# A change to a kernel

A Trainium2 kernel in raw Bass. Each change is traced through the code before it is run; then its result is given, and at the end why.

## The inputs

From the reference program:

~~~python
kernel_name = 'mk_adj_preln_d2_adj_r2_48e021'
~~~

The reference program's inputs, by name, type and shape:

~~~text
x: float32 [16, 512, 384]
adj: bool [16, 512, 512]
L0_gnn_Wq: float32 [384, 384]
L0_gnn_bq: float32 [384]
L0_gnn_Wk: float32 [384, 384]
L0_gnn_bk: float32 [384]
L0_gnn_Wv: float32 [384, 384]
L0_gnn_bv: float32 [384]
L0_gnn_Wf: float32 [384, 384]
L0_gnn_bf: float32 [384]
L1_gnn_W: float32 [12, 384, 32]
L1_gnn_b: float32 [32]
L1_gnn_w_src: float32 [12, 32, 1]
L1_gnn_w_dst: float32 [12, 32, 1]
L1_gnn_H_w: float32 [384, 384]
L1_gnn_H_b: float32 [384]
~~~

## The kernel

This version passes the check below. Parts that the changes do not touch are left out, as marked.

~~~python
from contextlib import ExitStack
import numpy as np
import concourse.bass as bass
from concourse import mybir
F32 = mybir.dt.float32
F32R = mybir.dt.float32r
BF16 = mybir.dt.bfloat16
U8 = mybir.dt.uint8
ALU = mybir.AluOpType
ACT = mybir.ActivationFunctionType
AX_X = mybir.AxisListType.X
START = 1
B, N, D = 16, 512, 384
P = 128
TT = N // P
FC = D // P
NH0, DH0 = 6, 64
NPAIR = NH0 // 2
NH1, DH1 = 12, 32
HG = P // DH1
NG = NH1 // HG
EPS = 1e-5
NEG = 9000000000000000.0
SCALE = 1.0 / DH0 ** 0.5
LEAKY = 0.2
DROW = 32
ROWS = DROW + NH1
def named(name, n):
    return [(name, i) for i in range(n)]
OPEN = named("norm1", TT) + [("q", 0), ("k", 0), ("q", 1), ("k", 1), ("v", 0), ("v", 1)]
OWN = ([("q", 2), ("k", 2)] + named("adj", TT) + named("out", TT)
       + [("norm2", 0), ("norm2", 1), ("gate", 0), ("norm2", 2), ("norm2", 3)] + named("feat", FC)
       + named("tok", TT) + [("gate", 1), ("uq", 0), ("gate", 2), ("gate", 3)])
FIRST = OPEN + [("v", 2), ("v", 3)]
TURN = OWN + OPEN + named("fin", TT) + [("v", 2), ("v", 3)]
LAST = OWN + named("fin", TT)
assert FIRST[-2:] == TURN[-2:]
assert len(FIRST) % 2 == 0 and len(TURN) % 2 == 0
def place(g, *name):
    last = isinstance(g, int) and g == B - 1
    if name not in FIRST:
        at, turns = (LAST if last else TURN).index(name), g
    elif isinstance(g, int) and g == 0:
        at, turns = FIRST.index(name) - len(FIRST), 0
    else:
        at, turns = TURN.index(name), g - 1
    at += len(FIRST)
    return at % 2, turns * (len(TURN) // 2) + at // 2, turns * len(TURN) + at
def build(nc, x, adj, wq, wk, wv, wf, w1, hw, bc, bf, hb, wsd, ident, pick_in, out):
    with ExitStack() as ctx:
        def sb(name, shape, dt=F32):
            return ctx.enter_context(nc.sbuf_tensor(name, shape, dt))
        def sem(name):
            return ctx.enter_context(nc.semaphore(name))
# ... lines 55 to 59 left out
        ident_b = sb("ident_b", [P, P], BF16)
        pick = sb("pick", [P, NH1], F32R)
        bias_c = sb("bias_c", [P, 3 * NPAIR + 1])
        bias_f, bias_h = (sb(n, [P, D]) for n in ("bias_f", "bias_h"))
# ... lines 64 to 82 left out
        v_tok = sb("v_tok", [P, TT, D])
# ... lines 84 to 95 left out
        rden = sb("rden", [P, 2, NG, HG])
        KB = 256
        arena = sb("arena", [P, 50 * KB])
        def view(start_kb, *shape):
            n = int(np.prod(shape))
            v = arena[:, int(start_kb * KB):int(start_kb * KB) + n]
            if len(shape) == 1:
                return v
            names_ = "abc"[:len(shape)]
            return v.rearrange("p (%s) -> p %s" % (" ".join(names_), " ".join(names_)),
                               **{c: s for c, s in zip(names_, shape)})
# ... lines 107 to 117 left out
        denT = view(42, N)
# ... lines 119 to 124 left out
        def bank(name):
            return ctx.enter_context(nc.psum_tensor(name, [P, N], F32))
# ... lines 127 to 129 left out
        acc = [bank("acc0"), bank("acc1")]
# ... lines 131 to 168 left out
        logits_used = sem("logits_used")
        dstat_step = sem("dstat_step")
        rows_ready = sem("rows_ready")
        rlo_ready = sem("rlo_ready")
        r_spread = sem("r_spread")
        hu_ready = sem("hu_ready")
        relu_ready = sem("relu_ready")
        max_ready = sem("max_ready")
        edge_ready = sem("edge_ready")
        last_edge_ready = sem("last_edge_ready")
        agg_done = sem("agg_done")
        num_drained = sem("num_drained")
        rden_ready = sem("rden_ready")
        pos_ready = sem("pos_ready")
        elu_exp = sem("elu_exp")
        diff_ready = sem("diff_ready")
        gated = sem("gated")
        out_ready = sem("out_ready")
        waits_passed = {e.engine: sem(f"waits_passed{i}")
                        for i, e in enumerate((nc.sync, nc.gpsimd, nc.vector, nc.tensor))}
        NCONST = 6 + 6
        def bank_of(g, *name):
            return work[place(g, *name)[0]]
        def mark_drained(ins, g, *name):
            ins.then_inc(work_drained[place(g, *name)[0]], 1)
        def drained(eng, g, *name):
            bank, before, _ = place(g, *name)
            eng.wait_ge(work_drained[bank], START + before + 1)
        def work_free(eng, g, *name):
            bank, before, _ = place(g, *name)
            eng.wait_ge(work_drained[bank], START + before)
        def prime(eng, *sems):
            for s in sems:
                eng.sem_inc(s, START)
        def settle(eng):
            eng.sem_inc(waits_passed[eng.engine], 1)
        def filled(eng, g, *name):
            eng.wait_ge(work_full, place(g, *name)[2] + 1)
        HI = 2 * TT + NPAIR
        STEPS = NG * TT
# ... lines 209 to 218 left out
            def load_x(b):
                sp.dma_start(x_in[:], x[b].rearrange("(t p) d -> p t d", p=P)).then_inc(x_loaded, 16)
            def load_adj(b):
                sp.dma_start(adj_u8[:], adj[b].rearrange("(t p) n -> p t n", p=P)).then_inc(adj_loaded, 16)
            def load_res(b):
                sp.dma_start(xres[:], x[b].rearrange("(t p) d -> p t d", p=P)).then_inc(res_loaded, 16)
            def store(b):
                for t in range(TT):
                    sp.wait_ge(out_ready, START + b * TT + t + 1)
                    settle(sp)
                    sp.dma_start(out[b, t * P:(t + 1) * P, :], xres[:, t]).then_inc(out_stored, 16)
# ... lines 230 to 246 left out
        def _(pool):
# ... lines 248 to 252 left out
            def make_mask(g):
                pool.wait_ge(adj_loaded, 16 * g + 16)
                settle(pool)
                for t in range(TT):
                    ins = nc.gpsimd.tensor_scalar(mask[:, t], adj_u8[:, t], -NEG, NEG, ALU.mult, ALU.add)
                ins.then_inc(mask_ready, 1)
            def normalise(g, h):
                pool.wait_ge(rinv_ready, START + g * NH0 + h + 1)
                settle(pool)
                for t in range(TT):
                    pr = probs[h % 3][:, t]
                    nc.gpsimd.tensor_scalar(pr, pr, rinv[:, h, t:t + 1], 1.0,
                                            ALU.mult, ALU.mult).then_inc(probs_ready, 1)
            def root(g, k):
                for t in range(TT):
                    pool.wait_ge(var_ready, (2 * g + k) * TT + t + 1)
                    s = slice(t, t + 1)
                    nc.gpsimd.tensor_tensor(rstd[:, s], var[:, s], mhalf[:, s], ALU.pow).then_inc(rstd_ready, 1)
            def norm1(g):
                for t in range(TT):
                    pool.wait_ge(shift_ready, 2 * g * TT + t + 1)
                    settle(pool)
                    nc.gpsimd.tensor_scalar(x_in[:, t], x_in[:, t], rstd[:, t:t + 1], shift[:, t:t + 1],
                                            ALU.mult, ALU.add).then_inc(xn_ready, 1)
# ... lines 277 to 289 left out
            def make_gate(b, t):
                pool.wait_ge(tanh_ready, b * TT + t + 1)
                settle(pool)
                nc.gpsimd.tensor_scalar(gate[:, t], gate[:, t], 0.5, 0.5, ALU.mult, ALU.add).then_inc(gate_ready, 1)
            def times_u(b, c):
                if c == 0:
                    drained(pool, b, "uq", 0)
                drained(pool, b, "tok", c)
                h = h_tok[:, c].rearrange("p (a e) -> p a e", a=NH1)
                nc.gpsimd.tensor_tensor(h, h, uqT[:, c, 0:NH1].unsqueeze(2).to_broadcast([P, NH1, DH1]),
                                        ALU.mult).then_inc(hu_ready, 1)
            def last_edge(b, n):
                pool.wait_ge(max_ready, b * STEPS + n + 1)
                if n >= 2:
                    pool.wait_ge(agg_done, b * STEPS + n - 1)
                nc.gpsimd.tensor_tensor(edge[:, (n * HG + HG - 1) % 8], t_ring[:, n % 2], adjT[:, n % TT],
                                        ALU.mult).then_inc(last_edge_ready, 1)
            def add_out(b, t):
                n = b * TT + t
                pool.wait_ge(diff_ready, START + n + 1)
                pool.wait_ge(out_ready, START + n)
                nc.gpsimd.tensor_tensor(fin_g[:], fin_q[:, t], gate[:, t], ALU.mult).then_inc(gated, 1)
                pool.wait_ge(gated, START + n + 1)
                nc.gpsimd.tensor_tensor(xres[:, t], fin_g[:], xres[:, t], ALU.add).then_inc(out_ready, 1)
            def graph(b, more):
                normalise(b, 1)
                normalise(b, 2)
# ... lines 317 to 364 left out
        def _(act):
            prime(act, num_drained, pT_ready[1])
            act.wait_ge(consts_in, 16 * NCONST)
            for n, s in zip(names, stage):
                nc.scalar.activation(w_hi[n][:], s, ACT.Copy, scale=-SCALE if n == "wq" else 1.0).then_inc(split_hi, 1)
            act.wait_ge(setup_done, 1)
            def norm2(b, t):
                act.wait_ge(shift_ready, (2 * b + 1) * TT + t + 1)
                nc.scalar.activation(hn[:, t], xres[:, t], ACT.Relu,
                                     bias=shift[:, t:t + 1], scale=rstd[:, t:t + 1]).then_inc(hn_ready, 1)
            def turned_high(g, name, t):
                filled(act, g, name, t)
                nc.scalar.activation(hT_hi[:, :, t * P:(t + 1) * P],
                                     bank_of(g, name, t)[:, 0:D].rearrange("p (c n) -> p c n", c=FC),
                                     ACT.Relu).then_inc(hi_ready, 1)
            def qk_hi(g, p, name):
                s, col = p % 2, "qk".index(name) * NPAIR + p
                filled(act, g, name, p)
                ps = bank_of(g, name, p)
                for i in range(2):
                    lo, hi = i * DH0, (i + 1) * DH0
                    ins = nc.scalar.activation((qs if name == "q" else kh)[lo:hi, s, i], ps[lo:hi], ACT.Identity,
                                               bias=bias_c[lo:hi, col:col + 1])
                ins.then_inc(qk_high, 1)
            def value(g, t):
                filled(act, g, "v", t)
                mark_drained(nc.scalar.activation(v_tok[:, t], bank_of(g, "v", t)[:, 0:D], ACT.Copy), g, "v", t)
            def exps(g, h, tiles=range(TT)):
                for t in tiles:
                    i = h * TT + t
                    act.wait_ge(smax_ready, START + g * NH0 * TT + i + 1)
                    if t == 0 and h >= 3:
                        act.wait_ge(turn_full, (g * NH0 + h - 2) * TT)
                    if t == 0 and h == 2:
                        act.wait_ge(diff_ready, START + g * TT)
                    if t == 0:
                        act.wait_ge(rinv_ready, START + g * NH0)
                    nc.scalar.activation(probs[h % 3][:, t], sm[:, i % 2], ACT.Exp, scale=-1.0,
                                         bias=nmax[:, h, t:t + 1],
                                         accum_out=rsum[:, h, t:t + 1]).then_inc(exp_ready, 1)
            def pT_copy(b, h, c):
                if h == 1 and c == 1:
                    act.wait_ge(gated, START + b * TT)
                if h in (2, 3) and c == 1:
                    act.wait_ge(ctx_full, b * NPAIR + 1)
                act.wait_ge(turn_full, (b * NH0 + h) * TT + c + 1)
                nc.scalar.activation((pT_early if h < 4 else pT_late)[h % 2][:, c], turn[1][:],
                                     ACT.Copy).then_inc(pT_ready[1], 1)
            def ctx_high(b, p):
                act.wait_ge(ctx_full, b * NPAIR + p + 1)
                nc.scalar.activation(ctx_hi[:, p], acc[p % 2][:], ACT.Identity,
                                     bias=bias_c[:, 2 * NPAIR + p:2 * NPAIR + p + 1]).then_inc(hi_ready, 1)
            def adj_copy(b, c):
                filled(act, b, "adj", c)
                act.wait_ge(edge_ready, START + b * STEPS * (HG - 1))
                act.wait_ge(last_edge_ready, START + b * STEPS)
                mark_drained(nc.scalar.activation(adjT[:, c], bank_of(b, "adj", c)[:, 0:N // 2].bitcast(BF16),
                                                  ACT.Relu, scale=-1.0, bias=1.0), b, "adj", c)
            def elu(b, t):
                act.wait_ge(pos_ready, b * TT + t + 1)
                nc.scalar.activation(fin_f[:, t % 2], fin_f[:, t % 2], ACT.Exp).then_inc(elu_exp, 1)
            def tanh_gate(b, t):
                drained(act, b, "gate", t)
                nc.scalar.activation(gate[:, t], gate[:, t], ACT.Tanh, scale=0.5).then_inc(tanh_ready, 1)
            def maxima(b, n):
                g, c = n // TT, n % TT
                h = g * HG + HG - 1
                if c == 0:
                    act.wait_ge(r_spread, b * NH1 + h + 1)
                act.wait_ge(last_edge_ready, START + b * STEPS + max(n - 1, 0))
                nc.scalar.activation(t_ring[:, n % 2], rbank[HG - 1][:], ACT.Relu, bias=nqT[:, c, h:h + 1]
                                     ).then_inc(relu_ready, 1)
                act.wait_ge(relu_ready, b * STEPS + n + 1)
                nc.scalar.activation(t_ring[:, n % 2], t_ring[:, n % 2], ACT.Identity,
                                     bias=uqT[:, c, DROW + h:DROW + h + 1]).then_inc(max_ready, 1)
            def sums_copy(b, g):
                act.wait_ge(agg_done, b * STEPS + (g + 1) * TT)
                nc.scalar.activation(numT[:, g], acc[0][:], ACT.Copy).then_inc(num_drained, 1)
            def graph(b, more):
                def turn_and_exps(h):
                    pT_copy(b, h, 1)
                    exps(b, h + 2, (0, 1))
                    pT_copy(b, h, 3)
                    exps(b, h + 2, (2, 3))
# ... lines 449 to 464 left out
                for t in range(TT):
                    if t + 1 < TT:
                        norm2(b, t + 1)
                    turned_high(b, "norm2", t)
                tanh_gate(b, 0)
                for c in range(FC):
                    filled(act, b, "feat", c)
                    ps = bank_of(b, "feat", c)
                    nc.scalar.activation(th[:, c], ps[:], ACT.Tanh).then_inc(th_ready, 1)
                    mark_drained(nc.scalar.activation(feat[:, c], ps[:], ACT.Identity,
                                                      bias=bias_c[:, 3 * NPAIR:3 * NPAIR + 1]), b, "feat", c)
                for t in range(TT):
                    filled(act, b, "tok", t)
                    mark_drained(nc.scalar.activation(h_tok[:, t], bank_of(b, "tok", t)[:, 0:D], ACT.Copy),
                                 b, "tok", t)
                act.wait_ge(dstat_step, b * 5 + 5)
                nc.scalar.activation(uq_rows[0:NH1], dd_rows[DROW:ROWS], ACT.Exp)
                nc.scalar.activation(uq_rows[DROW:ROWS], dd_rows[DROW:ROWS], ACT.Exp,
                                     scale=LEAKY - 1.0).then_inc(rows_ready, 1)
                act.wait_ge(logits_used, b + 1)
                nc.scalar.activation(r_full, x_rows, ACT.Exp, scale=1.0 - LEAKY)
                nc.scalar.activation(r_rows[0:NH1], x_rows, ACT.Exp, scale=1.0 - LEAKY).then_inc(rows_ready, 1)
                tanh_gate(b, 1)
                drained(act, b, "uq", 0)
                for n in range(STEPS):
                    maxima(b, n)
                    if n == 0:
                        tanh_gate(b, 2)
                    if n == 1:
                        tanh_gate(b, 3)
                    if more and n in (1, 2):
                        for t in (2 * n - 2, 2 * n - 1):
                            turned_high(b + 1, "norm1", t)
                    if more and n in (5, 6, 7, 8):
                        qk_hi(b + 1, (n - 5) // 2, "kq"[n % 2])
                    if more and n == 9:
                        value(b + 1, 0)
                    if n % TT == 0 and n > 0:
                        sums_copy(b, n // TT - 1)
                if more:
                    act.wait_ge(agg_done, b * STEPS + STEPS - 1)
                    exps(b + 1, 0, (0,))
                sums_copy(b, NG - 1)
                nc.scalar.activation(denT, acc[1][:], ACT.Copy).then_inc(num_drained, 1)
                if more:
                    exps(b + 1, 0, (1, 2))
                for t in range(TT):
                    elu(b, t)
                    if more:
                        i = t + 3
                        exps(b + 1, i // TT, (i % TT,))
                if more:
                    value(b + 1, 2)
                    value(b + 1, 3)
                    exps(b + 1, 1, (3,))
            for t in range(TT):
                turned_high(0, "norm1", t)
            for p in range(2):
                qk_hi(0, p, "q")
                qk_hi(0, p, "k")
            value(0, 0)
            value(0, 2)
            value(0, 3)
            exps(0, 0)
            exps(0, 1)
            with act.Fori(0, B - 1) as b:
                graph(b, True)
            graph(B - 1, False)
        @block.vector
        def _(dve):
            prime(dve, diff_ready, smax_ready, edge_ready, rinv_ready, pT_ready[0], *work_drained)
            nc.vector.memset(r_rows[:].bitcast(F32), 0.0)
            nc.vector.memset(kl[:].bitcast(F32), 0.0)
            dve.wait_ge(consts_in, 16 * NCONST)
            nc.vector.tensor_copy(ident_b[:], ident_f[:])
# ... lines 540 to 547 left out
            def tile_stats(g, k, t):
                nc.vector.bn_stats(stats[:, t], (xres if k else x_in)[:, t]).then_inc(stat_ready, 1)
            def mean(g, k, t):
                dve.wait_ge(stat_ready, (2 * g + k) * TT + t + 1)
                settle(dve)
                nc.vector.bn_aggr(mv[:, t], stats[:, t]).then_inc(mean_ready, 1)
            def variance(g, k, t):
                dve.wait_ge(mean_ready, (2 * g + k) * TT + t + 1)
                nc.vector.tensor_scalar(var[:, t:t + 1], mv[:, t, 1:2], EPS, None, ALU.add).then_inc(var_ready, 1)
            def shifts(g, k, t):
                dve.wait_ge(rstd_ready, (2 * g + k) * TT + t + 1)
                nc.vector.scalar_tensor_tensor(out=shift[:, t:t + 1], in0=mv[:, t, 0:1], scalar=-1.0,
                                               in1=rstd[:, t:t + 1], op0=ALU.mult, op1=ALU.mult
                                               ).then_inc(shift_ready, 1)
            def turned_low(g, k, name, t):
                dve.wait_ge(hi_ready, g * HI + k * (TT + NPAIR) + t + 1)
                s = slice(t * P, (t + 1) * P)
                mark_drained(nc.vector.scalar_tensor_tensor(
                    out=hT_lo[:, :, s], in0=bank_of(g, name, t)[:, 0:D].rearrange("p (c n) -> p c n", c=FC),
                    scalar=0.0, in1=hT_hi[:, :, s].bitcast(F32), op0=ALU.max, op1=ALU.subtract), g, name, t)
            def qk_low(g, p, name):
                s, w = p % 2, "qk".index(name)
                col = w * NPAIR + p
                dve.wait_ge(qk_high, (g * NPAIR + p) * 2 + w + 1)
                ps = bank_of(g, name, p)
                for i in range(2):
                    lo, hi = i * DH0, (i + 1) * DH0
                    o = (1 - i) * DH0
                    dst = qs[o:o + DH0, s, i] if w == 0 else kl[lo:hi, s, i]
                    ins = nc.vector.scalar_tensor_tensor(out=dst, in0=ps[lo:hi], scalar=bias_c[lo:hi, col:col + 1],
                                                         in1=(qs, kh)[w][lo:hi, s, i].bitcast(F32),
                                                         op0=ALU.add, op1=ALU.subtract)
                mark_drained(ins, g, name, p)
            def value(g, t):
                filled(dve, g, "v", t)
                mark_drained(nc.vector.tensor_copy(v_tok[:, t], bank_of(g, "v", t)[:, 0:D]), g, "v", t)
            def maxima(g, h, tiles=range(TT)):
                for t in tiles:
                    i = h * TT + t
                    dve.wait_ge(score_full, g * NH0 * TT + i + 1)
                    if i >= 2:
                        dve.wait_ge(exp_ready, g * NH0 * TT + i - 1)
                    settle(dve)
                    nc.vector.tensor_tensor_reduce(sm[:, i % 2], score[i % 2][:], mask[:, t], 1.0, 3.0e38,
                                                   ALU.add, ALU.min, nmax[:, h, t:t + 1]).then_inc(smax_ready, 1)
            def inverse(g, h):
                dve.wait_ge(exp_ready, (g * NH0 + h + 1) * TT)
                nc.vector.reciprocal(rinv[:, h], rsum[:, h]).then_inc(rinv_ready, 1)
            def pT_copy(b, h, c):
                if h == 1 and c == 0:
                    dve.wait_ge(gated, START + b * TT)
                if h in (2, 3) and c == 0:
                    dve.wait_ge(ctx_full, b * NPAIR + 1)
                dve.wait_ge(turn_full, (b * NH0 + h) * TT + c + 1)
                nc.vector.tensor_copy((pT_early if h < 4 else pT_late)[h % 2][:, c],
                                      turn[0][:]).then_inc(pT_ready[0], 1)
            def ctx_low(b, p):
                dve.wait_ge(hi_ready, b * HI + TT + p + 1)
                nc.vector.scalar_tensor_tensor(out=ctx_lo[:, p], in0=acc[p % 2][:],
                                               scalar=bias_c[:, 2 * NPAIR + p:2 * NPAIR + p + 1],
                                               in1=ctx_hi[:, p].bitcast(F32),
                                               op0=ALU.add, op1=ALU.subtract).then_inc(ctx_ready, 1)
            def residual(b, t):
                filled(dve, b, "out", t)
                mark_drained(nc.vector.tensor_tensor(xres[:, t], bank_of(b, "out", t)[:, 0:D], xres[:, t], ALU.add),
                             b, "out", t)
            def gate_sum(b, t):
                filled(dve, b, "gate", t)
                mark_drained(nc.vector.tensor_tensor(gate[:, t], bank_of(b, "gate", t)[:, 0:D], bias_h[:], ALU.add),
                             b, "gate", t)
            def edges(b, n):
                g, c = n // TT, n % TT
                for j in range(HG - 1):
                    if c == 0:
                        dve.wait_ge(r_spread, b * NH1 + g * HG + j + 1)
                    if j == 0 and n >= 2:
                        dve.wait_ge(agg_done, b * STEPS + n - 1)
                    q = DROW + g * HG + j
                    nc.vector.scalar_tensor_tensor(out=edge[:, (n * HG + j) % 8], in0=rbank[j][:],
                                                   scalar=uqT[:, c, q:q + 1], in1=adjT[:, c],
                                                   op0=ALU.max, op1=ALU.mult).then_inc(edge_ready, 1)
            def divide(b, t):
                n = b * TT + t
                filled(dve, b, "fin", t)
                ps = bank_of(b, "fin", t)
                nc.vector.reciprocal(rden[:, t % 2], ps[:, D:N].rearrange("p (j s) -> p s j", j=HG)[:, 0:NG]
                                     ).then_inc(rden_ready, 1)
                dve.wait_ge(rden_ready, n + 1)
                mark_drained(nc.vector.tensor_tensor(
                    fin_f[:, t % 2].rearrange("p (a e) -> p a e", a=NH1),
                    ps[:, 0:D].rearrange("p (a e) -> p a e", a=NH1),
                    rden[:, t % 2].rearrange("p g j -> p (g j)").unsqueeze(2).to_broadcast([P, NH1, DH1]),
                    ALU.mult), b, "fin", t)
                drained(dve, b, "fin", t)
                dve.wait_ge(gated, START + b * TT)
                nc.vector.scalar_tensor_tensor(out=fin_q[:, t], in0=fin_f[:, t % 2], scalar=0.0, in1=hn[:, t],
                                               op0=ALU.max, op1=ALU.subtract).then_inc(pos_ready, 1)
            def difference(b, t):
                dve.wait_ge(elu_exp, b * TT + t + 1)
                nc.vector.scalar_tensor_tensor(out=fin_q[:, t], in0=fin_f[:, t % 2], scalar=1.0,
                                               in1=fin_q[:, t], op0=ALU.min, op1=ALU.add).then_inc(diff_ready, 1)
            def graph(b, more):
                def turn_and_maxima(h, after_copy=None, between=lambda: None):
                    pT_copy(b, h, 0)
                    if after_copy is not None:
                        inverse(b, after_copy)
                    maxima(b, h + 2, (0, 1))
                    between()
                    pT_copy(b, h, 2)
                    maxima(b, h + 2, (2, 3))
                turn_and_maxima(0, after_copy=1)
                turn_and_maxima(1, after_copy=2, between=lambda: qk_low(b, 2, "q"))
                qk_low(b, 2, "k")
                inverse(b, 3)
                ctx_low(b, 0)
                turn_and_maxima(2)
                turn_and_maxima(3, after_copy=4)
                pT_copy(b, 4, 0)
                inverse(b, 5)
                pT_copy(b, 4, 2)
                pT_copy(b, 5, 0)
# ... lines 669 to 682 left out
                drained(dve, b, "out", 2)
                tile_stats(b, 1, 2)
                shifts(b, 1, 0)
                mean(b, 1, 2)
                variance(b, 1, 2)
                residual(b, 3)
                shifts(b, 1, 1)
                drained(dve, b, "out", 3)
                tile_stats(b, 1, 3)
                turned_low(b, 1, "norm2", 0)
                mean(b, 1, 3)
                variance(b, 1, 3)
                shifts(b, 1, 2)
                turned_low(b, 1, "norm2", 1)
                shifts(b, 1, 3)
                gate_sum(b, 0)
                turned_low(b, 1, "norm2", 2)
                turned_low(b, 1, "norm2", 3)
                if more:
                    dve.wait_ge(x_loaded, 16 * b + 32)
                    for step in (tile_stats, mean, variance, shifts):
                        for t in range(TT):
                            step(b + 1, 0, t)
                s0 = b * 5
                dve.wait_ge(logits_full, b + 1)
                rows = acc[1]
                nc.vector.tensor_reduce(dstat[DROW:ROWS, 0:1], rows[DROW:ROWS], AX_X, ALU.max).then_inc(dstat_step, 1)
                nc.vector.tensor_reduce(dstat[DROW:ROWS, 1:2], rows[DROW:ROWS], AX_X, ALU.min).then_inc(dstat_step, 1)
# ... lines 711 to 713 left out
                dve.wait_ge(dstat_step, s0 + 3)
                nc.vector.tensor_copy(dstat[0:NH1, 0:2], dstat[DROW:ROWS, 0:2]).then_inc(dstat_step, 1)
                nc.vector.tensor_scalar(dd_rows[DROW:ROWS], rows[DROW:ROWS], dstat[DROW:ROWS, 0:1], None,
                                        ALU.subtract).then_inc(dstat_step, 1)
                dve.wait_ge(dstat_step, s0 + 5)
                nc.vector.tensor_scalar(x_rows, rows[0:NH1], dstat[0:NH1, 0:1], dstat[0:NH1, 1:2],
                                        ALU.add, ALU.min).then_inc(logits_used, 1)
                gate_sum(b, 1)
                filled(dve, b, "uq", 0)
                uq_ps = bank_of(b, "uq", 0)[:, 0:TT * ROWS].rearrange("p (c r) -> p c r", c=TT)
                nc.vector.tensor_scalar(nqT[:], uq_ps[:, :, DROW:ROWS], -1.0, None, ALU.mult)
                for g in range(NG):
                    nc.vector.tensor_copy(u_den[:, :, g, :, g], uq_ps[:, :, g * HG:(g + 1) * HG])
                mark_drained(nc.vector.tensor_copy(uqT[:], uq_ps), b, "uq", 0)
                dve.wait_ge(rows_ready, 2 * b + 2)
                nc.vector.tensor_tensor(r_rows[DROW:ROWS], r_full, r_rows[0:NH1].bitcast(F32),
                                        ALU.subtract).then_inc(rlo_ready, 1)
                gate_sum(b, 2)
                drained(dve, b, "uq", 0)
                for n in range(STEPS):
                    edges(b, n)
                    if n == 0:
                        gate_sum(b, 3)
                    if not more:
                        continue
                    if n in (1, 2):
                        for t in (2 * n - 2, 2 * n - 1):
                            turned_low(b + 1, 0, "norm1", t)
                    if n in (5, 6, 7, 8):
                        qk_low(b + 1, (n - 5) // 2, "kq"[n % 2])
                    if n == 10:
                        value(b + 1, 1)
                if more:
                    dve.wait_ge(mask_ready, b + 2)
                    maxima(b + 1, 0, (0, 1, 2))
                dve.wait_ge(gate_ready, (b + 1) * TT)
                dve.wait_ge(h2p_ready, (b + 1) * TT)
                divide(b, 0)
                for t in range(1, TT):
                    if more:
                        maxima(b + 1, (t + 2) // TT, ((t + 2) % TT,))
                        if t == 2:
                            inverse(b + 1, 0)
                    divide(b, t)
                    difference(b, t - 1)
                if more:
                    maxima(b + 1, 1, (2,))
                difference(b, TT - 1)
                if more:
                    maxima(b + 1, 1, (3,))
            dve.wait_ge(x_loaded, 16)
            for step in (tile_stats, mean, variance, shifts):
                for t in range(TT):
                    step(0, 0, t)
            for t in range(TT):
                turned_low(0, 0, "norm1", t)
            for p in range(2):
                qk_low(0, p, "q")
                qk_low(0, p, "k")
            value(0, 1)
            dve.wait_ge(mask_ready, 1)
            maxima(0, 0)
            maxima(0, 1, [0])
            inverse(0, 0)
            maxima(0, 1, range(1, TT))
            with dve.Fori(0, B - 1) as b:
                graph(b, True)
            graph(B - 1, False)
        @block.tensor
        def _(pe):
            pe.wait_ge(setup_done, 1)
            def three(ps, l_hi, l_lo, r_hi, r_lo, chunks=range(FC)):
                for c in chunks:
                    for i, (l, r) in enumerate(((l_hi, r_hi), (l_hi, r_lo), (l_lo, r_hi))):
                        ins = nc.tensor.matmul(ps, l(c), r(c), start=(c == 0 and i == 0),
                                               stop=(c == FC - 1 and i == 2))
                return ins
            def cols(t, lo, hi=None):
                return lambda c: t[:, c, lo:lo + P]
            def whole(t):
                return lambda c: t[:, c, :]
            def turn_norm(g, k, name, t):
                work_free(pe, g, name, t)
                pe.wait_ge((xn_ready, hn_ready)[k], g * TT + t + 1)
                for c in range(FC):
                    ins = nc.tensor.transpose(bank_of(g, name, t)[:, c * P:(c + 1) * P],
                                              (x_in, hn)[k][:, t, c * P:(c + 1) * P], ident_f[:])
                ins.then_inc(work_full, 1)
            def by_feature(g, name, w, c):
                work_free(pe, g, name, c)
                three(bank_of(g, name, c)[:], cols(w_hi[w], c * P), cols(w_lo[w], c * P), whole(hT_hi),
                      whole(hT_lo)).then_inc(work_full, 1)
            def by_node(g, name, l_hi, l_lo, w, t, chunks=range(FC)):
                if 0 in chunks:
                    work_free(pe, g, name, t)
                ins = three(bank_of(g, name, t)[:, 0:D], cols(l_hi, t * P), cols(l_lo, t * P), whole(w_hi[w]),
                            whole(w_lo[w]), chunks)
                if FC - 1 in chunks:
                    ins.then_inc(work_full, 1)
            def hT_ready(g, name):
                drained(pe, g, name, TT - 2)
                drained(pe, g, name, TT - 1)
            def query_key(g, p, name):
                by_feature(g, name, "w" + name, p)
            def values(g, t):
                by_node(g, "v", hT_hi, hT_lo, "wv", t)
            def scores(g, h, tiles=range(TT)):
                s, i = (h // 2) % 2, h % 2
                for t in tiles:
                    n = h * TT + t
                    if i == 0 and t == 0:
                        drained(pe, g, "q", h // 2)
                        drained(pe, g, "k", h // 2)
                        pe.wait_ge(k_twice, (g * NPAIR + h // 2 + 1) * 2)
                    if n < 2:
                        if not isinstance(g, int):
                            pe.wait_ge(edge_ready, START + g * STEPS * (HG - 1) - 2 + n)
                    else:
                        pe.wait_ge(smax_ready, START + g * NH0 * TT + n - 1)
                    q = qs[:, s, i, t * P:(t + 1) * P]
                    nc.tensor.matmul(score[n % 2][:], q, kh[:, s, i], start=True, stop=False)
                    nc.tensor.matmul(score[n % 2][:], q, kl[:, s, i], start=False, stop=True).then_inc(score_full, 1)
            def turn_probs(b, h, c):
                for t in range(TT):
                    if c == 0:
                        pe.wait_ge(probs_ready, b * NH0 * TT + h * TT + t + 1)
                    if t == 0:
                        pe.wait_ge(pT_ready[c % 2], START + b * NH0 * 2 + (h * TT + c) // 2)
                    ins = nc.tensor.transpose(turn[c % 2][:, t * P:(t + 1) * P], probs[h % 3][:, t, c * P:(c + 1) * P],
                                              ident_f[:])
                ins.then_inc(turn_full, 1)
            def context(b, p, c):
                if p == 0 and c == 0:
                    pe.wait_ge(num_drained, START + b * (NG + 1))
                    drained(pe, b, "v", TT - 2)
                    drained(pe, b, "v", TT - 1)
                if p == 2 and c == 0:
                    pe.wait_ge(ctx_ready, b * NPAIR + 1)
                pe.wait_ge(pT_ready[c % 2], START + b * NH0 * 2 + (2 * p + 1) * 2 + c // 2 + 1)
                for i in range(2):
                    f = (2 * p + i) * DH0
                    ins = nc.tensor.matmul(acc[p % 2][i * DH0:(i + 1) * DH0], v_tok[:, c, f:f + DH0],
                                           (pT_late if p == 2 else pT_early)[i][:, c],
                                           start=(c == 0), stop=(c == TT - 1))
                if c == TT - 1:
                    ins.then_inc(ctx_full, 1)
            def turn_adj(b, c):
                work_free(pe, b, "adj", c)
                for t in range(TT):
                    ins = nc.tensor.transpose(bank_of(b, "adj", c)[:, t * P // 2:(t + 1) * P // 2].bitcast(BF16),
                                              mask[:, t, c * P:(c + 1) * P], ident_b[:])
                ins.then_inc(work_full, 1)
            def gate_product(b, t):
                by_node(b, "gate", hT_hi, hT_lo, "hw", t)
            def logits(b, c):
                pe.wait_ge(th_ready, b * FC + c + 1)
                ins = nc.tensor.matmul(acc[1][0:ROWS], wsd_f[:, c], th[:, c], start=(c == 0), stop=(c == FC - 1))
                if c == FC - 1:
                    ins.then_inc(logits_full, 1)
            def turn_feat(b, t):
                work_free(pe, b, "tok", t)
                for c in range(FC):
                    ins = nc.tensor.transpose(bank_of(b, "tok", t)[:, c * P:(c + 1) * P],
                                              feat[:, c, t * P:(t + 1) * P], ident_f[:])
                ins.then_inc(work_full, 1)
            def spread(b, g, j):
                if g > 0:
                    if j < HG - 1:
                        pe.wait_ge(edge_ready, START + b * STEPS * (HG - 1) + (g * TT - 1) * (HG - 1) + j + 1)
                    else:
                        pe.wait_ge(relu_ready, b * STEPS + g * TT)
                h = g * HG + j
                nc.tensor.matmul(rbank[j][:], pick[:, h:h + 1].to_broadcast([P, P]), r_rows[:], start=True,
                                 stop=True).then_inc(r_spread, 1)
            def aggregate(b, n):
                g, c = n // TT, n % TT
                pe.wait_ge(edge_ready, START + b * STEPS * (HG - 1) + (n + 1) * (HG - 1))
                pe.wait_ge(last_edge_ready, START + b * STEPS + n + 1)
                if g == 0:
                    pe.wait_ge(hu_ready, b * TT + c + 1)
                if c == 0 and g > 0:
                    pe.wait_ge(num_drained, START + b * (NG + 1) + g)
                for j in range(HG):
                    f = (g * HG + j) * DH1
                    nc.tensor.matmul(acc[0][j * DH1:(j + 1) * DH1], h_tok[:, c, f:f + DH1],
                                     edge[:, (n * HG + j) % 8], start=(c == 0), stop=(c == TT - 1),
                                     skip_group_check=True)
                for j in range(HG):
                    ins = nc.tensor.matmul(acc[1][j * DH1:(j + 1) * DH1], u_den[:, c, g, j],
                                           edge[:, (n * HG + j) % 8], start=(n == 0),
                                           stop=(n == STEPS - 1), skip_group_check=True)
                ins.then_inc(agg_done, 1)
            def turn_sums(b, t):
                if t == 0:
                    pe.wait_ge(num_drained, START + (b + 1) * (NG + 1))
                work_free(pe, b, "fin", t)
                ps = bank_of(b, "fin", t)
                for g in range(NG):
                    nc.tensor.transpose(ps[:, g * P:(g + 1) * P], numT[:, g, t * P:(t + 1) * P], ident_f[:])
                nc.tensor.transpose(ps[:, D:N], denT[:, t * P:(t + 1) * P], ident_f[:]).then_inc(work_full, 1)
            def graph(b, more):
                def turn_and_scores(h):
                    for c in range(TT):
                        turn_probs(b, h, c)
                        scores(b, h + 2, (c,))
                turn_and_scores(0)
                query_key(b, 2, "q")
# ... lines 921 to 945 left out
                for t in (2, 3):
                    by_node(b, "out", ctx_hi, ctx_lo, "wf", t)
                turn_norm(b, 1, "norm2", 0)
                turn_norm(b, 1, "norm2", 1)
                drained(pe, b, "norm2", 0)
# ... lines 951 to 968 left out
                for c in range(TT):
                    ins = nc.tensor.transpose(bank_of(b, "uq", 0)[:, c * ROWS:(c + 1) * ROWS],
                                              uq_rows[:, c * P:(c + 1) * P], ident_f[0:ROWS, 0:ROWS])
                ins.then_inc(work_full, 1)
                gate_product(b, 2)
                pe.wait_ge(rlo_ready, b + 1)
                for j in range(HG):
                    spread(b, 0, j)
                gate_product(b, 3)
                for n in range(STEPS):
                    if more and n == STEPS - 1:
                        scores(b + 1, 0, (0, 1))
                    aggregate(b, n)
                    if n % TT == TT - 2 and n < STEPS - 2:
                        for j in range(HG):
                            spread(b, n // TT + 1, j)
                    if not more:
                        continue
                    if n in (0, 1):
                        for t in (2 * n, 2 * n + 1):
                            turn_norm(b + 1, 0, "norm1", t)
                    if n == 3:
                        hT_ready(b + 1, "norm1")
                    if n in (3, 4, 5, 6):
                        query_key(b + 1, (n - 3) // 2, "kq"[n % 2])
                    if n in (7, 8):
                        values(b + 1, n - 7)
                if more:
                    scores(b + 1, 0, (2,))
                for t in range(TT):
                    turn_sums(b, t)
                    if more:
                        scores(b + 1, (t + 3) // TT, ((t + 3) % TT,))
                if more:
                    values(b + 1, 2)
                    values(b + 1, 3)
                    scores(b + 1, 1, (3,))
            for t in range(TT):
                turn_norm(0, 0, "norm1", t)
            hT_ready(0, "norm1")
            for p in range(2):
                query_key(0, p, "q")
                query_key(0, p, "k")
            for t in range(TT):
                values(0, t)
            scores(0, 0)
            scores(0, 1)
# ... lines 1016 to 1018 left out
def host_layout(a):
    def rep(v):
        return np.ascontiguousarray(np.broadcast_to(v, (P, D)))
    wsd = np.zeros((D, ROWS), np.float32)
    for h in range(NH1):
        wsd[h * DH1:(h + 1) * DH1, h] = a["L1_gnn_w_src"][h, :, 0]
        wsd[h * DH1:(h + 1) * DH1, DROW + h] = a["L1_gnn_w_dst"][h, :, 0]
    pick = np.zeros((P, NH1), np.float32)
    for h in range(NH1):
        pick[h, h] = 1.0
        pick[DROW + h, h] = 1.0
    return {
# ... lines 1031 to 1033 left out
        "bc": np.concatenate([a["L0_gnn_b" + n].reshape(FC, P).T for n in "qkv"]
                             + [np.tile(a["L1_gnn_b"], HG)[:, None]], axis=1),
# ... lines 1036 to 1040 left out
def kernel(**inputs):
# ... lines 1042 to 1046 left out
    for name, v in arrays.items():
        v = np.ascontiguousarray(v)
        feed["in_" + name] = v
        aps[name] = nc.dram_tensor("in_" + name, v.shape, mybir.dt.from_np(v.dtype), kind="ExternalInput").ap()
    out = nc.dram_tensor("out_x", (B, N, D), F32, kind="ExternalOutput").ap()
# ... lines 1052 to 1055 left out
~~~

## The check

Each version is built for the chip and then run in the instruction-level simulator with its race detector on. The run must end, and the outputs must be finite and agree with the reference within bounds. A version can fail by a data race, a semaphore race, a deadlock, NaN or inf, wrong values, a read of memory that it has not written, or a refusal by the build. The simulator fills memory that was never written with NaN and refuses most reads of bytes that still belong to an earlier tile. The race detector takes semaphore waits and drains, with what follows from them, as order. Queue order serves between TensorE's matmuls and transposes, except in the row-tile case below; on another engine it does not order a compute instruction's write after an earlier compute instruction's read, whatever the distance. It also counts as data races, when nothing orders them, two engines on one PSUM bank and 32-partition quadrant, reads included; two matmuls from different row tiles of one tiling mode into one bank and quadrant; and two Pool instructions in which different Q7 cores both read or both write the same 16 partitions, the cores being counted from each operand's start partition. A wait on an engine's compute instruction covers its earlier compute instructions. Most reads of SBUF or PSUM bytes last written under another tensor's name are refused, padding included.

## Change 1, to the kernel above

~~~diff
--- before.py
+++ after.py
@@ -27,12 +27,12 @@
 ROWS = DROW + NH1
 def named(name, n):
     return [(name, i) for i in range(n)]
-OPEN = named("norm1", TT) + [("q", 0), ("k", 0), ("q", 1), ("k", 1), ("v", 0), ("v", 1)]
+OPEN = named("norm1", TT) + [("q", 0), ("k", 0), ("q", 1), ("k", 1), ("v", 0)]
 OWN = ([("q", 2), ("k", 2)] + named("adj", TT) + named("out", TT)
        + [("norm2", 0), ("norm2", 1), ("gate", 0), ("norm2", 2), ("norm2", 3)] + named("feat", FC)
        + named("tok", TT) + [("gate", 1), ("uq", 0), ("gate", 2), ("gate", 3)])
-FIRST = OPEN + [("v", 2), ("v", 3)]
-TURN = OWN + OPEN + named("fin", TT) + [("v", 2), ("v", 3)]
+FIRST = OPEN + [("v", 1), ("v", 2), ("v", 3)]
+TURN = OWN + OPEN + named("fin", TT) + [("v", 1), ("v", 2), ("v", 3)]
 LAST = OWN + named("fin", TT)
 assert FIRST[-2:] == TURN[-2:]
 assert len(FIRST) % 2 == 0 and len(TURN) % 2 == 0
@@ -178,6 +178,7 @@
         last_edge_ready = sem("last_edge_ready")
         agg_done = sem("agg_done")
         num_drained = sem("num_drained")
+        den_drained = sem("den_drained")
         rden_ready = sem("rden_ready")
         pos_ready = sem("pos_ready")
         elu_exp = sem("elu_exp")
@@ -505,11 +506,12 @@
                     act.wait_ge(agg_done, b * STEPS + STEPS - 1)
                     exps(b + 1, 0, (0,))
                 sums_copy(b, NG - 1)
-                nc.scalar.activation(denT, acc[1][:], ACT.Copy).then_inc(num_drained, 1)
                 if more:
                     exps(b + 1, 0, (1, 2))
                 for t in range(TT):
                     elu(b, t)
+                    if more and t == TT - 1:
+                        value(b + 1, 1)
                     if more:
                         i = t + 3
                         exps(b + 1, i // TT, (i % TT,))
@@ -522,9 +524,8 @@
             for p in range(2):
                 qk_hi(0, p, "q")
                 qk_hi(0, p, "k")
-            value(0, 0)
-            value(0, 2)
-            value(0, 3)
+            for t in range(TT):
+                value(0, t)
             exps(0, 0)
             exps(0, 1)
             with act.Fori(0, B - 1) as b:
@@ -578,9 +579,6 @@
                                                          in1=(qs, kh)[w][lo:hi, s, i].bitcast(F32),
                                                          op0=ALU.add, op1=ALU.subtract)
                 mark_drained(ins, g, name, p)
-            def value(g, t):
-                filled(dve, g, "v", t)
-                mark_drained(nc.vector.tensor_copy(v_tok[:, t], bank_of(g, "v", t)[:, 0:D]), g, "v", t)
             def maxima(g, h, tiles=range(TT)):
                 for t in tiles:
                     i = h * TT + t
@@ -626,18 +624,18 @@
                     nc.vector.scalar_tensor_tensor(out=edge[:, (n * HG + j) % 8], in0=rbank[j][:],
                                                    scalar=uqT[:, c, q:q + 1], in1=adjT[:, c],
                                                    op0=ALU.max, op1=ALU.mult).then_inc(edge_ready, 1)
+            def inverse_den(b, t):
+                filled(dve, b, "fin", t)
+                nc.vector.reciprocal(rden[:, t % 2], bank_of(b, "fin", t)[:, D:N].rearrange("p (j s) -> p s j", j=HG)
+                                     [:, 0:NG]).then_inc(rden_ready, 1)
             def divide(b, t):
-                n = b * TT + t
-                filled(dve, b, "fin", t)
-                ps = bank_of(b, "fin", t)
-                nc.vector.reciprocal(rden[:, t % 2], ps[:, D:N].rearrange("p (j s) -> p s j", j=HG)[:, 0:NG]
-                                     ).then_inc(rden_ready, 1)
-                dve.wait_ge(rden_ready, n + 1)
+                dve.wait_ge(rden_ready, b * TT + t + 1)
                 mark_drained(nc.vector.tensor_tensor(
                     fin_f[:, t % 2].rearrange("p (a e) -> p a e", a=NH1),
-                    ps[:, 0:D].rearrange("p (a e) -> p a e", a=NH1),
+                    bank_of(b, "fin", t)[:, 0:D].rearrange("p (a e) -> p a e", a=NH1),
                     rden[:, t % 2].rearrange("p g j -> p (g j)").unsqueeze(2).to_broadcast([P, NH1, DH1]),
                     ALU.mult), b, "fin", t)
+            def positive(b, t):
                 drained(dve, b, "fin", t)
                 dve.wait_ge(gated, START + b * TT)
                 nc.vector.scalar_tensor_tensor(out=fin_q[:, t], in0=fin_f[:, t % 2], scalar=0.0, in1=hn[:, t],
@@ -692,8 +690,8 @@
                 turned_low(b, 1, "norm2", 0)
                 mean(b, 1, 3)
                 variance(b, 1, 3)
+                turned_low(b, 1, "norm2", 1)
                 shifts(b, 1, 2)
-                turned_low(b, 1, "norm2", 1)
                 shifts(b, 1, 3)
                 gate_sum(b, 0)
                 turned_low(b, 1, "norm2", 2)
@@ -741,24 +739,28 @@
                             turned_low(b + 1, 0, "norm1", t)
                     if n in (5, 6, 7, 8):
                         qk_low(b + 1, (n - 5) // 2, "kq"[n % 2])
-                    if n == 10:
-                        value(b + 1, 1)
                 if more:
                     dve.wait_ge(mask_ready, b + 2)
-                    maxima(b + 1, 0, (0, 1, 2))
+                    maxima(b + 1, 0, (0, 1))
+                dve.wait_ge(agg_done, (b + 1) * STEPS)
+                nc.vector.tensor_copy(denT, acc[1][:]).then_inc(den_drained, 1)
+                if more:
+                    maxima(b + 1, 0, (2,))
                 dve.wait_ge(gate_ready, (b + 1) * TT)
                 dve.wait_ge(h2p_ready, (b + 1) * TT)
-                divide(b, 0)
-                for t in range(1, TT):
-                    if more:
+                for t in range(TT + 1):
+                    if t < TT:
+                        inverse_den(b, t)
+                    if more and t > 0:
                         maxima(b + 1, (t + 2) // TT, ((t + 2) % TT,))
-                        if t == 2:
-                            inverse(b + 1, 0)
-                    divide(b, t)
-                    difference(b, t - 1)
-                if more:
-                    maxima(b + 1, 1, (2,))
-                difference(b, TT - 1)
+                    if t < TT:
+                        divide(b, t)
+                    if more and t == 2:
+                        inverse(b + 1, 0)
+                    if t > 0:
+                        difference(b, t - 1)
+                    if t < TT:
+                        positive(b, t)
                 if more:
                     maxima(b + 1, 1, (3,))
             dve.wait_ge(x_loaded, 16)
@@ -770,7 +772,6 @@
             for p in range(2):
                 qk_low(0, p, "q")
                 qk_low(0, p, "k")
-            value(0, 1)
             dve.wait_ge(mask_ready, 1)
             maxima(0, 0)
             maxima(0, 1, [0])
@@ -844,7 +845,7 @@
                 ins.then_inc(turn_full, 1)
             def context(b, p, c):
                 if p == 0 and c == 0:
-                    pe.wait_ge(num_drained, START + b * (NG + 1))
+                    pe.wait_ge(num_drained, START + b * NG)
                     drained(pe, b, "v", TT - 2)
                     drained(pe, b, "v", TT - 1)
                 if p == 2 and c == 0:
@@ -892,7 +893,7 @@
                 if g == 0:
                     pe.wait_ge(hu_ready, b * TT + c + 1)
                 if c == 0 and g > 0:
-                    pe.wait_ge(num_drained, START + b * (NG + 1) + g)
+                    pe.wait_ge(num_drained, START + b * NG + g)
                 for j in range(HG):
                     f = (g * HG + j) * DH1
                     nc.tensor.matmul(acc[0][j * DH1:(j + 1) * DH1], h_tok[:, c, f:f + DH1],
@@ -905,7 +906,8 @@
                 ins.then_inc(agg_done, 1)
             def turn_sums(b, t):
                 if t == 0:
-                    pe.wait_ge(num_drained, START + (b + 1) * (NG + 1))
+                    pe.wait_ge(num_drained, START + (b + 1) * NG)
+                    pe.wait_ge(den_drained, b + 1)
                 work_free(pe, b, "fin", t)
                 ps = bank_of(b, "fin", t)
                 for g in range(NG):
@@ -991,12 +993,14 @@
                         hT_ready(b + 1, "norm1")
                     if n in (3, 4, 5, 6):
                         query_key(b + 1, (n - 3) // 2, "kq"[n % 2])
-                    if n in (7, 8):
-                        values(b + 1, n - 7)
+                    if n == 7:
+                        values(b + 1, 0)
                 if more:
                     scores(b + 1, 0, (2,))
                 for t in range(TT):
                     turn_sums(b, t)
+                    if more and t == TT - 1:
+                        values(b + 1, 1)
                     if more:
                         scores(b + 1, (t + 3) // TT, ((t + 3) % TT,))
                 if more:
~~~

### Trace

**Step 1. The hunks.**
- Order lists: `("v", 1)` moves from `OPEN` to behind `fin` in `TURN`, and stays in `FIRST`. Touches `place`, the two work banks, `work_drained`, `work_full`.
- New semaphore `den_drained`.
- ScalarE: the `denT` copy goes; `value(b + 1, 1)` is added after `elu(b, 3)`; the prologue does all four `value`s.
- VectorE: `value` goes; `divide` is split into `inverse_den`, `divide`, `positive`.
- VectorE: `turned_low(b, 1, "norm2", 1)` now stands before `shifts(b, 1, 2)`.
- VectorE tail: copies `acc[1]` to `denT` and increments `den_drained`; loop re-ordered; prologue `value(0, 1)` removed.
- TensorE: `num_drained` counts use `NG`; `turn_sums` also waits on `den_drained`; `values(b + 1, 1)` follows `turn_sums(b, 3)`.

**Step 2. Bank order.** `OWN` has 2+4+4+5+3+4+4 = 26 entries and `OPEN` now 9. `FIRST` is 9+3 = 12 and `TURN` is 26+9+4+3 = 42, both even, and both end in v2, v3. For graph 1, positions are v0 at 34+12 = 46, fin0..3 of graph 0 at 47..50, v1 at 51, v2 at 52, v3 at 53. TensorE issues `values(b+1, 0)` at n=7, then fin0..3, v1, v2, v3: the same order. In `FIRST`, v1 is at 9. The context wait for v2 with a symbolic b=0 gives bank 0 and before = -21+26 = 5, so START+6; bank 0 holds positions 0, 2, 4, 6, 8, 10, six drains. The count agrees.

**Step 3. Is `v_tok[:, 1]` covered before `context`?** v1's drain is now on ScalarE, ahead of v2 and v3 there. `drained(pe, b, "v", TT - 2)` and `TT - 1` wait on later ScalarE instructions, which cover it. Closed.

**Step 4. `num_drained`.** Each graph now gives three increments, from `sums_copy` with g=0, 1, 2. Before aggregate with g=1 the wait is START+3b+1, and `turn_sums` waits START+3(b+1). For b=0 these are 2 and 4, which match a prime of 1 plus one and plus three copies. Closed.

**Step 5. `denT` and `acc[1]`.** The VectorE copy reads PSUM and writes fp32 SBUF, which is legal. It waits `agg_done` at 12(b+1), so every matmul into `acc[1]` is complete. TensorE waits `den_drained` at b+1 before the `denT` transpose, and later `context` writes to `acc[1]` stand behind that wait. ScalarE reads `acc[0]` meanwhile, a different bank. The neighbouring arena views are left out (lines 107 to 124). The `agg_done` wait carries TensorE's waits on VectorE's `edge_ready` and on Pool's `last_edge_ready`, the latter behind ScalarE's `max_ready`. The printed lines show no conflict.

**Step 6. `rden` and `fin_f`.** The Trainium skill's VectorE page says the DRAIN does not make a same-engine read-after-write safe, and by the check queue order does not serve for an overwrite on VectorE either, so waits or explicit drains are needed. `divide(b, t)` waits `rden_ready` at 4b+t+1 for its own reciprocal. `inverse_den(b, 2)` rewrites `rden[:, 0]` after `positive(b, 0)` waited `drained` on fin0, so the old read is over. `divide(b, 2)` overwrites `fin_f[:, 0]`, last read by `difference(b, 0)`; reciprocal 2 was issued after that read, and waiting on reciprocal 2 covers it. For t=3 the same holds with `difference(b, 1)`. Closed.

**Step 7. Does the tail cycle?** VectorE: maxima 0, 1, copy, maxima 2, reciprocal 0, divide 0, positive 0, reciprocal 1, maxima 3, divide 1, difference 0, positive 1. `difference(b, 0)` needs `elu(b, 0)`, which needs positive 0, already issued. `turn_sums(b, 2)` needs fin0 drained, by divide 0. v1 at 51 needs fin2 drained, by divide 2; v3 needs v1 drained, and ScalarE's `value(b+1, 1)` stands before `value(b+1, 3)`. At t=4, maxima gives index 6//4 = 1, tile 2, needing exp count 5, that is `exps(b+1, 1, (0,))`, which stands before `elu(b, 2)`. No cycle here.

**Step 8. Does moving `turned_low(b, 1, "norm2", 1)` cycle?** The VectorE order at b=0 is now: `shifts(0)`, `shifts(1)`, `turned_low` 0, `mean` 3, `variance` 3, `turned_low` 1, `shifts(2)`.

`turned_low` 1 waits `hi_ready` at `g * HI + k * (TT + NPAIR) + t + 1` = 0+7+1+1 = 9. The increments are four from norm1, three from `ctx_high`, then one per norm2 `turned_high`: tile 0 gives 8 and tile 1 gives 9. Hence `turned_high(b, "norm2", 1)` must have run.

ScalarE runs:
`for t in range(TT): if t + 1 < TT: norm2(b, t + 1)`, then `turned_high(b, "norm2", t)`.
- t=0: `norm2(b, 1)` needs `shift_ready` 4+1+1 = 6; then `turned_high` 0.
- t=1: `norm2(b, 2)` first, waiting `act.wait_ge(shift_ready, (2 * b + 1) * TT + t + 1)` = 4+2+1 = 7; only then `turned_high` 1.

`shift_ready` is incremented in `shifts` on VectorE: four for norm1 of graph 0, then `shifts(b, 1, 0)` and `shifts(b, 1, 1)`, six in all. The seventh is `shifts(b, 1, 2)`, now behind VectorE's wait for `hi_ready` 9.

**Step 9. Can something else release it?** `shift_ready` is not primed in either printed `prime` call. The next graph's `shifts` come later in VectorE's own stream, so they cannot help. Could another instruction supply `hi_ready` 9? The other incrementers, `turned_high` 2 and 3 of this norm2, `turned_high` of the next norm1 and the next `ctx_high`, lie later on ScalarE, behind the blocked `norm2(b, 2)`. The partly left-out ScalarE `graph` lines 449 to 464 precede this loop; the printed loop itself holds `norm2` 2 before `turned_high` 1. In the old order `shifts` 2 stood before `turned_low` 1 and supplied the 7. Thus ScalarE waits for VectorE's `shifts` 2, and VectorE waits for ScalarE's `turned_high` 1, on every schedule.

**Step 10. Weighing.** Steps 2 to 7 close on printed waits and counts. Step 8 is a certain cycle, met already in graph 0, before the first use of `denT` or the new tail. The forecast is a deadlock: VectorE held at `hi_ready` 9 and ScalarE at `shift_ready` 7.

Verdict before the run: it deadlocks (chance of passing: 3 in 100).

### Result

The version deadlocked.

~~~text
DeadlockException: Deadlock detected!
simulate(): machine quiescent with 10 timeline(s) still parked — deadlock:
  Core 0: ACT waits for DVE, DVE waits for ACT.
  The program has branches, so an instruction said to be still to come may never run.
  Core 0: ACT is stuck at I-980 (Activation, kernel.py:374): shift_ready (Sem112) is 6 and must be >= 7. DVE I-1847 (TensorScalarPtr, kernel.py:560) adds 1 on each pass of its loop, and DVE is stuck in that loop at I-1877; 11 more instructions would add to it.
  Core 0: DVE is stuck at I-1877 (TensorScalarPtr, kernel.py:566): hi_ready (Sem120) is 8 and must be >= 9. ACT I-846 (Activation, kernel.py:416) adds 1 on each pass of its loop, and ACT is stuck in that loop at I-980; 17 more instructions would add to it.
  Core 0: PE is stuck at I-3130 (RegisterAlu, just before kernel.py:800): work_drained1 (Sem119) is 12 and must be >= 13. ACT I-852 (Activation, kernel.py:422) adds 1 on each pass of its loop, and ACT is stuck in that loop at I-980; 35 more instructions would add to it.
  Core 0: PL is stuck at I-323 (TensorTensor, kernel.py:329): hn_ready (Sem114) is 2 and must be >=
~~~

## Trying a fix

Step 8 found this cycle: ACT holds `shift_ready` at 6 short of 7 in `norm2(b, 2)`, and DVE holds `hi_ready` at 8 short of 9 in `turned_low` 1. The repair must issue `shifts(b, 1, 2)` before `turned_low(b, 1, "norm2", 1)`.

~~~diff
--- before.py
+++ after.py
@@ -691,6 +691,6 @@
                 mean(b, 1, 3)
                 variance(b, 1, 3)
+                shifts(b, 1, 2)
                 turned_low(b, 1, "norm2", 1)
-                shifts(b, 1, 2)
                 shifts(b, 1, 3)
                 gate_sum(b, 0)
~~~

With the swap, `shifts(b, 1, 2)` supplies `shift_ready` 7 before VectorE waits for `hi_ready` 9, so `norm2(b, 2)` and then `turned_high` 1 can run. The rest of the change now runs for the first time: the `denT` copy, the split `divide`, the later v1. Their printed counts and waits agree. The main risk is an arena view in the left-out lines that overlaps `denT`, whose writer is now VectorE. A pass is likely. Chance of passing: 86 in 100.

The patched version passed the check.

The run confirms that the cycle is gone and that the rest of the change passes with it, though its hunks were not tested singly and the patched version was not run on a chip. It is a cure; it gives up only the earlier `turned_low`. In the try, "holds" marks the engine that waits; the missing increments are VectorE's for `shift_ready` and ScalarE's for `hi_ready`. "The repair must issue" is too strong: by the printed lines ScalarE could instead issue `turned_high(b, "norm2", t)` before `norm2(b, t + 1)`, untried, giving up its one-tile lead.

## Why change 1 failed

The deciding rule comes from the code: each engine's stream stops at an unmet wait, so an increment behind that wait cannot release it. Before the change, VectorE issued `shifts(b, 1, 2)` first, so ScalarE's one-tile lead in `norm2` was supplied. The Trainium skill's page on debugging hangs names unsatisfiable semaphore waits as a cause of kernel hangs, so a chip would hang as well; not run.

The trace in hindsight. The forecast of the deadlock was right. Step 8 decided it, and step 9 excluded another source for the two counts; both hold. Step 5 left the arena neighbours of `denT` open, because those view lines are left out, and step 9 named the left-out ScalarE `graph` lines 449 to 464 but rested on the printed loop; the counts 6 and 8 in the message bear it out. The patched version keeps the `denT` copy, the new bank order, the `num_drained` counts and the re-ordered tail, so the check found no fault in what steps 2 to 7 closed.

To carry over. When an instruction with a wait is moved ahead of an increment on one engine, find who supplies the awaited count and check whether that engine, earlier in its own stream, waits for the increment that was passed over, directly or through waits of other engines. Count both semaphores for the tile concerned, above all where the other engine runs one tile ahead.
